# A change to a kernel

A Trainium2 kernel in raw Bass. Each change is traced through the code before it is run; then its result is given, and at the end why.

## The inputs

The reference program's inputs, by name, type and shape:

~~~text
x: float32 [8, 128, 128]
ctx_1024: float32 [8, 128, 128]
mask_Bx1xSxS2_if1: int32 [8, 1, 128, 128]
mask_BxSx1_ff1: float32 [8, 128, 1]
L0_xattn_Wv: float32 [128, 128]
L0_xattn_bv: float32 [128]
L0_xattn_Wk: float32 [128, 128]
L0_xattn_bk: float32 [128]
L0_xattn_Wq: float32 [128, 128]
L0_xattn_bq: float32 [128]
L0_xattn_Wo: float32 [128, 128]
L0_xattn_bo: float32 [128]
L0_xattn_rel_emb: float32 [128, 128]
L0_ffn_clip_x: float32 [1]
L0_ffn_clip_down: float32 [1]
L0_ffn_w_gate: float32 [352, 128]
L0_ffn_w_up: float32 [352, 128]
L0_ffn_w_down: float32 [128, 352]
L1_xattn_wq_w: float32 [128, 128]
L1_xattn_wq_b: float32 [128]
L1_xattn_wk_w: float32 [128, 128]
L1_xattn_wk_b: float32 [128]
L1_xattn_wv_w: float32 [128, 128]
L1_xattn_wv_b: float32 [128]
L1_xattn_wo_w: float32 [128, 128]
L1_xattn_wo_b: float32 [128]
L1_ffn_wqkv: float32 [2, 128, 1536]
L1_ffn_q_scale: float32 [2, 64]
L1_ffn_k_scale: float32 [2, 64]
L1_ffn_wo: float32 [2, 512, 128]
L1_ffn_ln_g: float32 [2, 128]
L1_ffn_ln_b: float32 [2, 128]
L1_ffn_w1: float32 [2, 128, 682]
L1_ffn_b1: float32 [2, 682]
L1_ffn_w2: float32 [2, 341, 128]
L1_ffn_b2: float32 [2, 128]
~~~

## The kernel

This version passes the check below. Parts that the changes do not touch are left out, as marked.

~~~python
from contextlib import ExitStack
import numpy as np
import concourse.bass as bass
from concourse import mybir
# ... lines 5 to 10 stand in the diff
P = 128
NB = 8
T = NB * P
H, D = 16, 8
G, HG = 2, 8
LH, LD = 8, 64
FT0 = (128, 128, 96)
I0 = sum(FT0)
FT1 = (128, 128, 85)
HID = sum(FT1)
QC = 8
NCH = P // QC
RING = 4
HD = 6
# ... lines 25 to 31 stand in the diff
A_WQ, A_WK, A_WV, A_WO, A_BV, A_BO, A_BQK, A_REL, A_AM, A_END = 0, 256, 512, 640, 768, 896, 1024, 1028, 1028 + 512, 1548
B_WQ, B_WK, B_WV, B_WO, B_BV, B_BO, B_BQK, B_END = 0, 128, 256, 384, 512, 640, 768, 770
Q_WG, Q_WU, Q_WD, Q_CLIP, Q_END = 0, 384, 768, 1120, 1122
F_QKV, F_WO, F_W1, F_W2, F_B1, F_B2, F_LN, F_SC, F_END = 0, 1536, 2048, 2730, 3114, 3120, 3248, 3250, 3250 + 128
# ... lines 36 to 67 left out
def build(nc, x_d, ctxT_d, maskT_d, const_d, l0_d, ffn0_d, l1_d, f_d, out_d):
    with ExitStack() as stack:
        def sb(name, shape, dt=F32):
            return stack.enter_context(nc.sbuf_tensor(name, [P, *shape], dt))
        sems = {}
        def sem(name):
            if name not in sems:
                sems[name] = stack.enter_context(nc.semaphore(name))
            return sems[name]
        X = sb("X", [NB, P])
# ... lines 78 to 80 left out
        YT = sb("YT", [T])
# ... lines 82 to 100 left out
        full = sb("full", [2 * G, T])
        rest = sb("rest", [T])
        St = sb("St", [2, 512])
        PT = sb("PT", [HG * NB * P])
# ... lines 105 to 113 left out
        lnv = sb("lnv", [NB])
        r0 = sb("r0", [NB])
        nt = sb("nt", [2, NB])
        rstd = sb("rstd", [NB])
# ... lines 118 to 124 stand in the diff
        wqT = sb("wqT", [2, I0], BF16)
# ... lines 126 to 132 stand in the diff
        pmax = sb("pmax", [2])
        gmax = sb("gmax", [2])
        asc = sb("asc", [2])
        ainv = sb("ainv", [2])
# ... lines 137 to 149 left out
        def view(base, at, *shape):
            size = int(np.prod(shape))
            names = "abcd"[:len(shape)]
            v = base[:, at:at + size]
            return v if len(shape) == 1 else v.rearrange(f"p ({' '.join(names)}) -> p {' '.join(names)}",
                                                         **dict(zip(names, shape)))
        Z = view(zv[:, :], 0, NB, P)
        VP0 = zv[:, :]
        ps = stack.enter_context(nc.psum_tensor("ps", [P, 8, 512], F32))
        St_b = St[:, :, 0:256].bitcast(BF16)
        turned_b = ps[:, 4:6, 0:256].bitcast(BF16)
        big = PT[:, :]
        HID0 = view(big, 0, 3, T)
# ... lines 163 to 168 stand in the diff
        gelu = view(big, 7168, 4, 256)
        blkf = blk[:, :, :, :, :].rearrange("p a b c d -> p (a b c d)").bitcast(F32)
        OA = full[:, 3, :].rearrange("p (j c) -> p j c", j=2)
        OU = full[:, 3, 0:512].rearrange("p (j c) -> p j c", j=2)
        PA = (view(blkf, 4096, HG, NB, P), view(big, 0, HG, NB, P))
        VPAD = view(blkf, 0, D + 1 + 2 * NB * H * (D + 1))
        kblk = view(blkf, 4096, HG, NB, P)
        R = view(blkf, 0, 2, T)
        SQ = view(blkf, 4096, T)
        T2 = view(blkf, 5120, T)
        QT = view(blkf, 6144, 2, 4, P)
        KT = view(blkf, 7168, 2, 4, P)
        VL = view(blkf, 9216, 3, LH, LD)
        LOT = full[:, 0, 0:512].rearrange("p (a b) -> p a b", a=4)
        hT = full[:, 1, :].rearrange("p (n t) -> p n t", n=NB)
        block = stack.enter_context(nc.Block())
        @block.sync
        def _(sp):
            sp.dma_start(X[:, :, :], x_d).then_inc(sem("x_in"), 16)
# ... lines 188 to 196 left out
            for done, lo, hi in ((2, 0, 4), (3, 4, 6), (4, 6, 8)):
                sp.wait_ge(sem("result"), done)
                sp.dma_start(out_d[:, lo:hi, :], Z[:, lo:hi, :]).then_inc(sem("stored"), 16)
            sp.wait_ge(sem("stored"), 48)
        @block.tensor
        def _(pe):
            mm, tr = nc.tensor.matmul, nc.tensor.transpose
            def add(out, l, r, start=False):
# ... lines 205 to 346 left out
            for m in range(2):
                for t, r in enumerate(FT0):
# ... lines 349 to 353 left out
            for t, r in enumerate(FT0):
# ... lines 355 to 366 left out
                mm(ps[:, 5, 0:P], pmax[:, k:k + 1].to_broadcast([P, P]), ident, start=True, stop=True).then_inc(sem("spread"), 1)
            pe.wait_ge(sem("wqT"), 6)
            spread_max(0)
            pe.wait_ge(sem("v"), 2)
# ... lines 371 to 377 stand in the diff
                    i = mm(ps[0:r, 2 * (u % 2) + m, :], wqT[:, m, P * t:P * t + r],
                           xq[:, 512 * c:512 * (c + 1)], start=True, stop=True)
                i.then_inc(sem("gateup"), 1)
            spread_max(1)
            unread(9, 0)
            for n in range(NB):
# ... lines 384 to 390 stand in the diff
                if n % 4 == 3:
                    i.then_inc(sem("down_ps"), 1)
            def queries1(h):
# ... lines 394 to 400 left out
                mm(ps[:, 4 + h, :], w_x1[:, B_WQ:B_WQ + P], YT[:, 512 * h:512 * (h + 1)], start=True, stop=True)\
                    .then_inc(sem("proj_ps"), 1)
            def scores1(n, c):
# ... lines 404 to 410 left out
                for g in range(G):
                    r = 64 * g
                    i = mm(ps[:, 2 * c + g, :].rearrange("p (h k) -> p h k", h=4),
                           full[r:r + 64, 2, P * n:P * (n + 1)], kblk[r:r + 64, 4 * c:4 * c + 4, n, :],
# ... lines 415 to 448 left out
            def turn_first_z():
                pe.wait_ge(sem("res_added"), 5)
                for n in range(4):
                    pe.wait_ge(sem("z_in"), n + 1)
                    i = tr(ps[:, 7, n * P:(n + 1) * P], Z[:, n, :], ident)
                i.then_inc(sem("zT_ps"), 1)
            def turn_second_z():
                pe.wait_ge(sem("lexp"), 2)
                for n in range(4, NB):
                    pe.wait_ge(sem("z_in"), n + 1)
                    i = tr(ps[:, 4, (n % 4) * P:(n % 4 + 1) * P], Z[:, n, :], ident)
                i.then_inc(sem("zT_ps"), 1)
            def turn_next_z(i, q):
                j = q % 4
                pe.wait_ge(sem("z_down"), q + 1)
                pe.wait_ge(sem("lexp"), 2 * i + 2)
                for n in range(2):
                    t = tr(ps[:, 4, P * n:P * (n + 1)], Z[:, 2 * j + n, :], ident)
# ... lines 467 to 482 left out
            def turn_qk(i):
# ... lines 484 to 486 left out
                elif i >= 2:
                    pe.wait_ge(sem("loT"), i - 1)
# ... lines 489 to 494 left out
            def score_band(i):
                if i >= 1:
                    pe.wait_ge(sem("lexp"), 2 * i)
# ... lines 498 to 509 left out
            def project_o(i):
                pe.wait_ge(sem("loT"), i + 1)
                if i >= 1:
                    pe.wait_ge(sem("z"), i)
                else:
                    pe.wait_ge(sem("res_added"), 6)
                for j in range(4):
                    m = mm(ps[:, 7, 0:P], LOT[:, j, :], w_f[:, i // NB, F_WO + P * j:F_WO + P * (j + 1)],
                           start=(j == 0), stop=(j == 3))
                m.then_inc(sem("lwo_ps"), 1)
            def turn_p(i):
                if i + 1 < 2 * NB:
                    pe.wait_ge(sem("kT"), i + 2)
                for c in range(2):
                    pe.wait_ge(sem("p_norm"), 2 * i + c + 1)
                    for j in range(4):
                        t = tr(ps[:, 5 + c, P * j:P * (j + 1)], S1[:, i % 2, P * (4 * c + j):P * (4 * c + j + 1)], ident)
                    t.then_inc(sem("pT_ps"), 1)
            def weigh(i):
                pe.wait_ge(sem("qkv_read"), i + 1)
                pe.wait_ge(sem("p_turned"), 2 * i + 2)
                for h in range(LH):
                    j, c = h // 2, h % 2
                    m = mm(ps[64 * c:64 * (c + 1), 5, P * j:P * (j + 1)], VL[:, i % 3, h, :],
                           P1[:, i % 2, P * (4 * c + j):P * (4 * c + j + 1)],
                           start=(j == 0), stop=True, skip_group_check=True)
                m.then_inc(sem("lo_ps"), 1)
            def shift_tokens(i, q):
                j = q % 4
                pe.wait_ge(sem("z"), 2 * q + 2)
                pe.wait_ge(sem("lexp"), 2 * i + 1 if i < 2 * NB else 4 * NB)
                if i >= 2 * NB:
                    pe.wait_ge(sem("yT"), 6 + q)
                mm(ps[:, 3, 0:P].rearrange("p (n e) -> p n e", n=2), const[:, C_SHIFT:C_SHIFT + P],
                   Z[:, 2 * j:2 * j + 2, 64:128], start=True, stop=True).then_inc(sem("shift_ps"), 1)
            def turn_norm(i, q):
                j = q % 4
                pe.wait_ge(sem("lexp"), 2 * i + 1 if i < 2 * NB else 4 * NB)
# ... lines 548 to 551 left out
            def hidden_third(q, t, first):
                l, j = divmod(q, 4)
                r = FT1[t]
                for m in range(2):
                    x = mm(ps[0:r, first + t, 256 * m:256 * (m + 1)],
                           w_f[:, l, F_W1 + HID * m + P * t:F_W1 + HID * m + P * t + r],
                           YT[:, 256 * j:256 * (j + 1)], start=(m == 0), stop=True, skip_group_check=True)
                x.then_inc(sem("w1_ps"), 1)
# ... lines 560 to 570 left out
            def last_hidden():
                pe.wait_ge(sem("yT"), 14)
                pe.wait_ge(sem("loT"), 2 * NB)
# ... lines 574 to 584 left out
            def down(i, q):
                l, j = divmod(q, 4)
                pe.wait_ge(sem("ghid"), 3 * q + 3)
                pe.wait_ge(sem("z"), min(i - 1, 2 * NB))
                if i > 2 * NB:
                    pe.wait_ge(sem("result"), q - 4)
                for n in range(2):
                    for t, r in enumerate(FT1):
                        m = mm(ps[:, 7, P * n:P * (n + 1)], HG_[0:r, t, P * (2 * j + n):P * (2 * j + n + 1)],
                               w_f[0:r, l, F_W2 + P * t:F_W2 + P * (t + 1)], start=(n == 0 and t == 0), stop=(t == 2),
                               skip_group_check=True)
                m.then_inc(sem("w2_ps"), 1)
# ... lines 597 to 658 left out
            def quarter_down_tile(i):
# ... lines 660 to 662 left out
                down(i, q)
                if i + 2 < 2 * NB:
                    qkv(i + 2, 2, 3)
                shift_tokens(i, q + 1)
# ... lines 667 to 675 left out
                project_o(i - 1)
                turn_p(i)
                if i + 1 < 2 * NB:
                    score_heads(i + 1)
                weigh(i)
            def quarter_hidden_tile(i):
                q = (i - 4) // 2
                if i + 2 < 2 * NB:
                    qkv(i + 2, 0, 2)
                project_o(i - 1)
                if i + 2 < 2 * NB:
                    qkv(i + 2, 2, 3)
                turn_norm(i, q)
                turn_qk(i + 1)
                pe.wait_ge(sem("yT"), 7 + q)
                score_band(i + 1)
                hidden_wait(i, q)
                for t in range(3):
                    hidden_third(q, t, 0)
# ... lines 695 to 713 stand in the diff
        @block.vector
        def _(dve):
            v = nc.vector
            done = [0]
            def step(i):
                i.then_inc(sem("dve_steps"), 1)
                done[0] += 1
            def settle():
                dve.wait_ge(sem("dve_steps"), done[0])
            def norm(k, src, dst, name, lo=0, hi=NB):
                moments(k, src, lo, hi)
                normalise(k, src, dst, name, lo, hi)
            step(v.memset(mv[:, :, 2:3], EPS))
            settle()
            def moments(k, src, lo, hi):
                for n in range(lo, hi):
                    step(v.bn_stats(stats[:, n, :], src[:, n, :]))
                settle()
                for n in range(lo, hi):
                    step(v.bn_aggr(mv[:, n, 0:2], stats[:, n, :]))
                settle()
                v.tensor_reduce(ve[:, lo:hi], mv[:, lo:hi, 1:3], AX.X, ALU.add).then_inc(sem("ln_var"), 1)
            def normalise(k, src, dst, name, lo, hi):
                dve.wait_ge(sem("ln_var"), k + 1)
                dve.wait_ge(sem("ln_root"), k + 1)
                newton(ve[:, lo:hi], r0[:, lo:hi], nt[:, :, lo:hi], rstd[:, lo:hi])
                for n in range(lo, hi):
                    v.tensor_scalar(dst[:, n, :], src[:, n, :], mv[:, n, 0:1], rstd[:, n:n + 1],
                                    ALU.subtract, ALU.mult).then_inc(sem(name), 1)
            def newton(x, r, tmp, out):
                step(v.tensor_tensor(tmp[:, 0, :], r, r, ALU.mult))
                settle()
# ... lines 746 to 770 left out
            def set_ring(c):
                g, q = c // NCH, (c % NCH) * QC
                heads = HG if c < RING - 1 else HD
                src = (part, part1)[g][:, :, :].rearrange("p b (n t o) -> p (b n) t o", n=NB, o=1)[:, :, q:q + QC, :]
                keep = const[:, C_ROWMASK:C_ROWMASK + HG].rearrange("p (x y h) -> p x y h", x=1, y=1)
                v.tensor_tensor(ring[:, c % RING, :, :, :, 0:heads].rearrange("p b n q h -> p (b n) q h"),
                                src.to_broadcast([P, 2 * NB, QC, heads]),
                                keep[:, :, :, 0:heads].to_broadcast([P, 2 * NB, QC, heads]),
                                ALU.mult).then_inc(sem("ring"), 1)
            def take_values(a):
                dve.wait_ge(sem("v_ps"), a + 1)
                for c in range(2):
                    rows = VP0[:, D + 1:].rearrange("p (n h d) -> p n h d", n=NB, h=H)
                    i = v.tensor_tensor((rows, V1)[a][:, 4 * c:4 * c + 4, :, 0:D],
                                        ps[:, (6, 0)[a] + c, :].rearrange("p (n h d) -> p n h d", n=4, h=H),
                                        (w_x[:, A_BV:A_BV + P], w_x1[:, B_BV:B_BV + P])[a].rearrange("p (o h d) -> p o h d", o=1, h=H)
                                        .to_broadcast([P, 4, H, D]), ALU.add)
# ... lines 788 to 790 left out
            def divide(g, c):
# ... lines 792 to 797 left out
                settle()
                step(v.tensor_tensor(r, r, w_x[:, A_AM + 4 * c:A_AM + 4 * c + 4].rearrange("p (n o) -> p n o", o=1)
                                     .to_broadcast([P, 4, HG]), ALU.mult))
                settle()
                for k in range(2):
                    out = O[:, 4 * c:4 * c + 4, 64 * g:64 * (g + 1)].rearrange("p n (j k d) -> p n j k d", k=2, d=D)
                    i = v.tensor_tensor(out[:, :, :, k, :], o[:, :, k, 0:D].rearrange("p (n j) d -> p n j d", n=4),
                                        halves[:, :, k:k + 1].rearrange("p (n j) o -> p n j o", n=4).to_broadcast([P, 4, 4, D]),
                                        ALU.mult)
# ... lines 807 to 809 left out
            def add_projection(a, c):
                dve.wait_ge(sem("bias_added"), a + 1)
                dve.wait_ge(sem("wo_ps"), 2 * a + c + 1)
                x = X[:, 4 * c:4 * c + 4, :]
# ... lines 814 to 830 stand in the diff
                i = v.tensor_scalar(kblk[:, h, :, :], full[:, 0, :].rearrange("p (n t) -> p n t", n=NB),
                                    const[:, C_ROWMASK + h:C_ROWMASK + h + 1], None, ALU.mult)
                if h < HG - 1:
                    step(i)
                else:
                    i.then_inc(sem("key_blocks"), 1)
            def quantise_weight(k):
                if k == 0:
                    dve.wait_ge(sem("ffn0_in"), 16)
                r = P if k == 6 else FT0[k % 3]
                src = w_f0[:, Q_WD:Q_WD + I0] if k == 6 else w_f0[0:r, Q_WG + P * k:Q_WG + P * (k + 1)]
                out = wd_i[:, :] if k == 6 else wq_i[0:r, k // 3, k % 3, :]
                tmp = wtmp if k == 6 else wtmp[0:r, 0:P]
                sc, inv = wsc[0:r, k:k + 1], winv[0:r, k:k + 1]
                step(v.tensor_reduce(sc, src, AX.X, ALU.max, apply_absolute_value=True))
                settle()
                step(v.tensor_scalar(sc, sc, 1.0 / QMAX, None, ALU.mult))
                settle()
# ... lines 849 to 855 stand in the diff
            dve.wait_ge(sem("x_in"), 16)
            norm(0, X, Y, "y")
            dve.wait_ge(sem("const_in"), 16)
            step(v.tensor_copy(ident_b[:, :], ident))
            step(v.tensor_scalar(negid_b[:, :], ident, -1.0, None, ALU.mult))
# ... lines 861 to 866 left out
            step(v.tensor_tensor(rest[:, 0:512], rel, flat(relU), ALU.subtract))
            settle()
            step(v.tensor_copy(flat(relW), rest[:, 0:512]))
            settle()
            v.tensor_tensor(flat(relX[64:128]), rest[64:128, 0:512], flat(relW[64:128]), ALU.subtract).then_inc(sem("st_set"), 1)
            dve.wait_ge(sem("mask_in"), 16)
            v.tensor_scalar(pen_b[:, :, :].rearrange("p n q -> p (n q)"), maskT, 0, MASKED,
                            ALU.is_equal, ALU.mult).then_inc(sem("penalties"), 1)
# ... lines 875 to 877 left out
            step(v.scalar_tensor_tensor(rest[:, :], two(0), w_x[:, A_BQK + 2:A_BQK + 3], stU[:, 0, :], ALU.add, ALU.subtract))
            settle()
            step(v.tensor_copy(stW[:, 0, :], rest[:, :]))
            settle()
            v.tensor_tensor(stX[64:128, 0, :], rest[64:128, :], stW[64:128, 0, :], ALU.subtract).then_inc(sem("st_set"), 1)
            dve.wait_ge(sem("proj"), 2)
            dve.wait_ge(sem("st_set"), 2)
            v.scalar_tensor_tensor(rest[:, :], two(2), w_x[:, A_BQK:A_BQK + 1], high_b, ALU.add, ALU.subtract)\
# ... lines 886 to 898 left out
            for c in range(G * NCH):
# ... lines 900 to 904 left out
                v.tensor_reduce(mneg[:, c % 2, :], turned_b[:, c % 2, :].rearrange("p (j k) -> p j k", j=4),
                                AX.X, ALU.max).then_inc(sem("chunk_max"), 1)
# ... lines 907 to 921 left out
                if c == NCH + 1:
                    dve.wait_ge(sem("clip_exp"), 1)
                    step(v.tensor_scalar(sig[:, :], clipe[:, :], 1.0, None, ALU.add))
                    settle()
# ... lines 926 to 936 left out
            moments(1, X, 0, 4)
            normalise(1, X, Y, "y", 0, 4)
            add_projection(0, 1)
            moments(2, X, 4, NB)
            take_values(1)
            normalise(2, X, Y, "y", 4, NB)
# ... lines 943 to 945 left out
            settle()
            v.tensor_tensor(pmax[:, 0:1], ymax[:, 0:1], ymax[:, 1:2], ALU.max).then_inc(sem("pmax"), 1)
            def activation_scale(k):
                dve.wait_ge(sem("spread"), k + 1)
                step(v.tensor_reduce(gmax[:, k:k + 1], ps[:, 5, 0:P], AX.X, ALU.max))
                settle()
                step(v.tensor_scalar(asc[:, k:k + 1], gmax[:, k:k + 1], sig[:, k:k + 1], 1.0 / QMAX, ALU.mult, ALU.mult))
                settle()
                step(v.reciprocal(ainv[:, k:k + 1], asc[:, k:k + 1]))
                settle()
# ... lines 956 to 962 stand in the diff
                key_block(h)
            for u in range(6):
                c, t, r = u // 3, u % 3, FT0[u % 3]
                h = HID0[0:r, t, 512 * c:512 * (c + 1)]
                dve.wait_ge(sem("silu"), u + 1)
                v.scalar_tensor_tensor(h, ps[0:r, 2 * (u % 2) + 1, :], gusc[0:r, 3 + t:4 + t], silu[0:r, u % 2, :],
                                       ALU.mult, ALU.mult).then_inc(sem("hid"), 1)
                dve.wait_ge(sem("hid"), u + 1)
                step(v.tensor_reduce(hmax[0:r, u:u + 1], h, AX.X, ALU.max, apply_absolute_value=True))
            settle()
            v.tensor_reduce(pmax[:, 1:2], hmax[:, :], AX.X, ALU.max).then_inc(sem("pmax"), 1)
# ... lines 974 to 981 stand in the diff
                x = X[:, 4 * c:4 * c + 4, :]
                step(v.scalar_tensor_tensor(t, ps[:, 6 + c, :].rearrange("p (n e) -> p n e", n=4), asc[:, 1:2],
                                            sdrow[:, :].rearrange("p (o e) -> p o e", o=1).to_broadcast([P, 4, P]),
                                            ALU.mult, ALU.mult))
                settle()
                v.tensor_tensor(x, t, x, ALU.add).then_inc(sem("res_added"), 1)
                dve.wait_ge(sem("res_added"), 3 + c)
            add_feed_forward(0)
            moments(3, X, 0, 4)
            normalise(3, X, Y, "y", 0, 4)
            add_feed_forward(1)
            moments(4, X, 4, NB)
            normalise(4, X, Y, "y", 4, NB)
            def divide_batch(n):
# ... lines 996 to 999 left out
                settle()
                v.tensor_tensor(O[:, n, :].rearrange("p (k x d) -> p x k d", k=2, d=D), o[:, :, :, 0:D],
                                r.rearrange("p x (k o) -> p x k o", o=1).to_broadcast([P, H // 2, 2, D]),
                                ALU.mult).then_inc(sem("o_norm"), 1)
            for u in range(G * NB):
                s = ps[:, 2 * (u % 2):2 * (u % 2) + 2, :].rearrange("p b (h k) -> p (b h) k", k=P)
                dve.wait_ge(sem("scores1"), u + 1)
                step(v.tensor_reduce(m1[:, u % 2, :], s, AX.X, ALU.max))
                if u == 12:
                    add_projection(1, 0)
                    moments(5, X, 0, 4)
                settle()
                if u >= 2:
                    dve.wait_ge(sem("turned1"), 2 * (u - 1))
                v.tensor_tensor(S1[:, u % 2, :].rearrange("p (h k) -> p h k", h=HG), s,
                                m1[:, u % 2, :].rearrange("p (h o) -> p h o", o=1).to_broadcast([P, HG, P]),
                                ALU.subtract).then_inc(sem("less_max"), 1)
# ... lines 1017 to 1023 left out
            def rotate(i):
# ... lines 1025 to 1041 left out
            def sum_squares(i):
                dve.wait_ge(sem("squared"), i + 1)
                step(v.tensor_reduce(ss_floor[:, :, 0], SQ.rearrange("p (h j) -> p h j", j=LD), AX.X, ALU.add))
                settle()
                v.tensor_reduce(ss[:, :], ss_floor[:, :, :], AX.X, ALU.max).then_inc(sem("ss"), 1)
            def unit_norm(i):
                dve.wait_ge(sem("root"), i + 1)
                dve.wait_ge(sem("pair_sum"), i + 1)
                newton(ss[:, :], lr0[:, :], lnt, lr[:, :])
                r = R[:, i % 2, :].rearrange("p (h j) -> p h j", j=LD)
                v.tensor_tensor(r, r, lr[:, :].rearrange("p (h o) -> p h o", o=1).to_broadcast([P, 2 * LH, LD]),
                                ALU.mult).then_inc(sem("rope"), 1)
            def largest(i):
                dve.wait_ge(sem("lscores"), i + 1)
                if i >= 2:
                    dve.wait_ge(sem("lexp"), 2 * (i - 1))
                v.tensor_reduce(lneg[:, i % 2, :], ps[:, 3:5, :].rearrange("p b (h k) -> p (b h) k", k=P),
                                AX.X, ALU.max, negate=True).then_inc(sem("lmax"), 1)
            def add_output(i):
                n = i % NB
                dve.wait_ge(sem("lwo_ps"), i + 1)
                if i >= NB:
                    dve.wait_ge(sem("z_down"), n // 2 + 1)
                v.tensor_tensor(Z[:, n, :], ps[:, 7, 0:P], Z[:, n, :], ALU.add).then_inc(sem("z"), 1)
            def normalise_p(i, c):
                dve.wait_ge(sem("lexp"), 2 * i + c + 1)
                r = lrec[:, 4 * c:4 * c + 4]
                step(v.reciprocal(r, lsum[:, i % 2, 4 * c:4 * c + 4]))
                settle()
                p = S1[:, i % 2, 512 * c:512 * (c + 1)].rearrange("p (h k) -> p h k", h=4)
                v.tensor_tensor(p, p, r.rearrange("p (h o) -> p h o", o=1).to_broadcast([P, 4, P]), ALU.mult)\
                    .then_inc(sem("p_norm"), 1)
            def gate_third(q, t):
# ... lines 1075 to 1077 left out
                v.scalar_tensor_tensor(HG_[0:r, t, 256 * j:256 * (j + 1)], ps[0:r, t + 4 * (q == 7), 0:256],
                                       w_f[0:r, l, F_B1 + t:F_B1 + t + 1], gelu[0:r, (3 * q + t) % 4, :],
                                       ALU.add, ALU.mult).then_inc(sem("ghid"), 1)
            def gate(q):
                for t in range(3):
                    gate_third(q, t)
            def add_down(q):
                j = q % 4
                dve.wait_ge(sem("z_bias"), q + 1)
                dve.wait_ge(sem("w2_ps"), q + 1)
                z = Z[:, 2 * j:2 * j + 2, :]
                v.tensor_tensor(z, ps[:, 7, 0:256].rearrange("p (n e) -> p n e", n=2), z, ALU.add)\
                    .then_inc(sem("z_down") if q < 4 else sem("result"), 1)
            def quarter_moments(q):
                dve.wait_ge(sem("halves"), q + 1)
                moments(7 + q, O, 2 * (q % 4), 2 * (q % 4) + 2)
            def quarter_rows(q):
                normalise(7 + q, O, Y, "y", 2 * (q % 4), 2 * (q % 4) + 2)
            rotate(0)
            sum_squares(0)
            divide_batch(4)
            unit_norm(0)
            divide_batch(5)
            rotate(1)
            sum_squares(1)
            largest(0)
            divide_batch(6)
            unit_norm(1)
            for i in range(4):
                if i >= 1:
                    largest(i)
                if i == 0:
# ... lines 1110 to 1119 stand in the diff
                    add_projection(1, 1)
                    moments(6, X, 4, NB)
                if i >= 1:
                    add_output(i - 1)
                if i == 3:
                    quarter_moments(0)
            for i in range(4, 2 * NB, 2):
                largest(i)
                unit_norm(i + 1)
                quarter_rows((i - 4) // 2)
                if i + 2 < 2 * NB:
                    rotate(i + 2)
                    sum_squares(i + 2)
# ... lines 1133 to 1157 stand in the diff
            add_down(7)
        @block.scalar
        def _(act):
            a = nc.scalar.activation
            done = [0]
            def step(i):
                i.then_inc(sem("act_steps"), 1)
                done[0] += 1
            def settle():
                act.wait_ge(sem("act_steps"), done[0])
            def root(x, tmp, out, name):
                step(a(tmp, x, ACT.Ln))
                settle()
                a(out, tmp, ACT.Exp, scale=-0.5).then_inc(sem(name), 1)
            def norm_root(k):
                if k == 0:
                    lo, hi = 0, NB
                elif k < 7:
                    lo, hi = 4 - 4 * (k % 2), 8 - 4 * (k % 2)
                else:
                    lo, hi = 2 * ((k - 7) % 4), 2 * ((k - 7) % 4) + 2
                act.wait_ge(sem("ln_var"), k + 1)
                root(ve[:, lo:hi], lnv[:, lo:hi], r0[:, lo:hi], "ln_root")
            def take_projection(k, w, slot, bank, bias, first=None):
                act.wait_ge(sem("proj_ps"), k + 1)
                src = ps[:, bank:bank + 2, :].rearrange("p b c -> p (b c)")
                if first is not None:
                    step(a(first, src, ACT.Identity, bias=w[:, bias:bias + 1]))
                a(full[:, slot, :], src, ACT.Identity, bias=w[:, bias:bias + 1]).then_inc(sem("proj"), 1)
            def take_norm(k, scale=1.0, bias=0.0):
# ... lines 1188 to 1195 left out
            roots = "natural_log_exp_and_others"
# ... lines 1197 to 1200 left out
            a(relX[0:64], relU[0:64], ACT.Copy).then_inc(sem("lower"), 1)
            act.wait_ge(sem("proj_ps"), 1)
            a(stU[:, 0, :], ps[:, 0:2, :].rearrange("p b c -> p (b c)"), ACT.Identity,
              bias=w_x[:, A_BQK + 2:A_BQK + 3]).then_inc(sem("proj"), 1)
            take_norm(0)
            act.wait_ge(sem("proj_ps"), 2)
            a(high_b, ps[:, 2:4, :].rearrange("p b c -> p (b c)"), ACT.Identity,
              bias=w_x[:, A_BQK:A_BQK + 1]).then_inc(sem("proj"), 1)
            act.wait_ge(sem("proj"), 2)
            a(part[64:128, 1, :], high_b[64:128, :], ACT.Copy).then_inc(sem("query_high"), 1)
            a(stX[0:64, 0, :], stU[0:64, 0, :], ACT.Copy).then_inc(sem("lower"), 1)
            take_projection(2, w_x, 1, 4, A_BQK + 3, stU[:, 1, :])
            take_projection(3, w_x, 3, 2, A_BQK + 1)
            def take_outputs(g, c):
                act.wait_ge(sem("o_ps"), 2 * g + c + 1)
                a(OA[:, c, :], ps[:, 6 + c, :], ACT.Copy).then_inc(sem("oa_taken"), 1)
            def set_ring_ends(c):
# ... lines 1218 to 1220 left out
                src = (part, part1)[g][:, :, :].rearrange("p b (n t) -> p (b n) t", n=NB)[:, :, q:q + QC]
# ... lines 1222 to 1228 left out
            for i in range(G * NCH + 2):
# ... lines 1230 to 1232 left out
                if i < G * NCH:
# ... lines 1234 to 1236 left out
                    a(St_b[:, i % 2, :], ps[:, i % 4, :], ACT.Copy).then_inc(sem("st_copied"), 1)
# ... lines 1238 to 1251 left out
            for m in range(2):
                a(wqT[:, m, :], ps[:, 4, 192 * m:192 * m + I0 // 2].bitcast(BF16), ACT.Copy).then_inc(sem("wqT"), 1)
            take_output(0, 1)
            norm_root(1)
            act.wait_ge(sem("wqT_ps"), 2)
            for t, r in enumerate(FT0):
                a(wdT[0:r, t, :], ps[0:r, 5, 64 * t:64 * (t + 1)].bitcast(BF16), ACT.Copy).then_inc(sem("wqT"), 1)
            norm_root(2)
# ... lines 1260 to 1269 stand in the diff
                act.wait_ge(sem("gateup"), u + 1)
                if u >= 2:
                    act.wait_ge(sem("hid"), u - 1)
# ... lines 1273 to 1282 stand in the diff
                a(YT[:, 512 * c:512 * (c + 1)], ps[:, 6 + c, :], ACT.Identity, bias=0.0, scale=1.0).then_inc(sem("yT"), 1)
                act.wait_ge(sem("proj_ps"), 6 + c)
                a(full[:, 2, 512 * c:512 * (c + 1)], ps[:, 4 + c, :], ACT.Identity, bias=w_x1[:, B_BQK:B_BQK + 1])\
                    .then_inc(sem("proj"), 1)
            def take_turned_z(h):
                act.wait_ge(sem("zT_ps"), h + 1)
                z = ps[:, (7, 4)[h], :].rearrange("p (n t) -> p n t", n=4)
                step(a(hT[0:64, 4 * h:4 * h + 4, :], z[0:64], ACT.Copy))
                a(hT[64:128, 4 * h:4 * h + 4, 1:P], z[64:128, :, 0:P - 1], ACT.Copy).then_inc(sem("zT"), 1)
            def take_next_z(q):
# ... lines 1293 to 1295 left out
                step(a(hT[0:64, 2 * j:2 * j + 2, :], z[0:64], ACT.Copy))
                a(hT[64:128, 2 * j:2 * j + 2, 1:P], z[64:128, :, 0:P - 1], ACT.Copy).then_inc(sem("zT"), 1)
            def square(i):
                act.wait_ge(sem("qk_ps"), i + 1)
                if i >= 1:
                    act.wait_ge(sem("ss"), i)
                a(SQ, ps[:, 0:2, :].rearrange("p b c -> p (b c)"), ACT.Square).then_inc(sem("squared"), 1)
            def take_v(i):
                act.wait_ge(sem("v_tile_ps"), i + 1)
                if i >= 3:
                    act.wait_ge(sem("lo_ps"), i - 2)
                a(VL[:, i % 3, :, 0:LD], ps[:, 2, :].rearrange("p (h d) -> p h d", h=LH), ACT.Copy)\
                    .then_inc(sem("qkv_read"), 1)
            def head_root(i):
                act.wait_ge(sem("ss"), i + 1)
                root(ss[:, :], lss[:, :], lr0[:, :], "root")
            def take_turned_o(i):
                act.wait_ge(sem("lo_ps"), i + 1)
                if i >= 1:
                    act.wait_ge(sem("lwo_ps"), i)
                a(LOT, ps[:, 5, :].rearrange("p (j t) -> p j t", j=4), ACT.Copy).then_inc(sem("loT"), 1)
            def take_turned_qk(i):
                act.wait_ge(sem("qkT_ps"), i + 1)
                if i >= 2:
                    act.wait_ge(sem("lscores"), i - 1)
                step(a(QT[:, i % 2, :, :], ps[:, 5, :].rearrange("p (j t) -> p j t", j=4), ACT.Copy))
                a(KT[:, i % 2, :, :], ps[:, 6, :].rearrange("p (j k) -> p j k", j=4), ACT.Copy).then_inc(sem("kT"), 1)
            def exponential_half(i, c):
                act.wait_ge(sem("lmax"), i + 1)
                if i >= 2:
                    act.wait_ge(sem("pT_ps"), 2 * (i - 1))
                for j in range(4):
                    k = 4 * c + j
                    e = a(S1[:, i % 2, P * k:P * (k + 1)], ps[:, 3 + c, P * j:P * (j + 1)], ACT.Exp,
                          bias=lneg[:, i % 2, k:k + 1], accum_out=lsum[:, i % 2, k:k + 1])
                e.then_inc(sem("lexp"), 1)
            def exponential(i):
                exponential_half(i, 0)
                exponential_half(i, 1)
            def take_turned_p(i):
                for c in range(2):
                    act.wait_ge(sem("pT_ps"), 2 * i + c + 1)
                    if i >= 2:
                        act.wait_ge(sem("lo_ps"), i - 1)
                    a(P1[:, i % 2, 512 * c:512 * (c + 1)], ps[:, 5 + c, :], ACT.Copy).then_inc(sem("p_turned"), 1)
            def take_lower_half(q):
                j = q % 4
                act.wait_ge(sem("z"), 2 * q + 2)
                step(a(O[:, 2 * j:2 * j + 2, 0:64], Z[:, 2 * j:2 * j + 2, 0:64], ACT.Copy))
            def take_shifted_half(q):
                j = q % 4
                settle()
                act.wait_ge(sem("shift_ps"), q + 1)
                a(O[:, 2 * j:2 * j + 2, 64:128], ps[:, 3, 0:P].rearrange("p (n e) -> p n e", n=2), ACT.Copy)\
                    .then_inc(sem("halves"), 1)
# ... lines 1351 to 1355 left out
            def take_gelu(q):
                l = q // 4
                for t, r in enumerate(FT1):
                    u = 3 * q + t
                    act.wait_ge(sem("w1_ps"), u + 1)
                    if u >= 4:
                        act.wait_ge(sem("ghid"), u - 3)
                    a(gelu[0:r, u % 4, :], ps[0:r, t + 4 * (q == 7), 256:512], ACT.Gelu,
                      bias=w_f[0:r, l, F_B1 + 3 + t:F_B1 + 4 + t]).then_inc(sem("gelu"), 1)
            def take_batch(n):
# ... lines 1366 to 1368 left out
                a(OU[:, n % 2, :], ps[:, 6, 0:2 * P], ACT.Copy).then_inc(sem("o_taken"), 1)
            U = G * NB
            for u in range(U + 1):
                if u >= 1:
                    w = u - 1
                    for c in range(2):
# ... lines 1375 to 1377 left out
                        a(P1[:, w % 2, 512 * c:512 * (c + 1)], ps[:, 4 + c, :], ACT.Copy).then_inc(sem("pt1"), 1)
                if u == 11:
                    take_output(1, 0)
                if u == 12:
                    norm_root(5)
# ... lines 1383 to 1385 left out
                if u == 15:
                    act.wait_ge(sem("scores1"), G * NB)
                    square(0)
# ... lines 1389 to 1393 left out
                if u == 16:
                    take_v(0)
            head_root(0)
            square(1)
            take_v(1)
            take_batch(7)
            take_turned_qk(0)
            head_root(1)
# ... lines 1402 to 1410 stand in the diff
                    take_output(1, 1)
                if i == 1:
                    take_turned_z(1)
                if i == 3:
                    take_lower_half(0)
                    take_shifted_half(0)
                take_v(i + 2)
                take_turned_p(i)
                head_root(i + 2)
                if i == 3:
                    norm_root(7)
            for i in range(4, 2 * NB, 2):
                q, more = (i - 4) // 2, i + 2 < 2 * NB
                take_turned_o(i - 1)
                exponential_half(i, 0)
                if more:
                    square(i + 2)
                exponential_half(i, 1)
                take_quarter_norm(q)
# ... lines 1430 to 1462 stand in the diff
            take_gelu(6)
            take_gelu(7)
        @block.gpsimd
        def _(pool):
# ... lines 1467 to 1472 left out
            def add_bias(k, bo, y):
                pool.wait_ge(sem("y"), y)
                g_.tensor_tensor(X[:, :, :], X[:, :, :], row(bo), ALU.add).then_inc(sem("bias_added"), 1)
# ... lines 1476 to 1492 left out
            for l in range(2):
                sc = w_f[:, l, F_SC:F_SC + P].rearrange("p (s j) -> p s j", s=2)
                g_.tensor_tensor(tabs[:, l, 0, :, :], rot[:, 0], sc, ALU.mult).then_inc(sem("pool_steps"), 1)
# ... lines 1496 to 1499 left out
            def sum_pairs(i):
                pool.wait_ge(sem("rotated"), i + 1)
                g_.tensor_tensor(R[:, i % 2, :], R[:, i % 2, :], T2, ALU.add).then_inc(sem("pair_sum"), 1)
# ... lines 1503 to 1549 left out
~~~

## The check

Each version is built for the chip and then run in the instruction-level simulator with its race detector on. The run must end, and the outputs must be finite and agree with the reference within bounds. A version can fail by a data race, a semaphore race, a deadlock, NaN or inf, wrong values, a read of memory that it has not written, or a refusal by the build. The simulator fills memory that was never written with NaN and refuses most reads of bytes that still belong to an earlier tile. The race detector takes semaphore waits and drains, with what follows from them, as order. Queue order serves between TensorE's matmuls and transposes, except in the row-tile case below; on another engine it does not order a compute instruction's write after an earlier compute instruction's read, whatever the distance. It also counts as data races, when nothing orders them, two engines on one PSUM bank and 32-partition quadrant, reads included; two matmuls from different row tiles of one tiling mode into one bank and quadrant; and two Pool instructions in which different Q7 cores both read or both write the same 16 partitions, the cores being counted from each operand's start partition. A wait on an engine's compute instruction covers its earlier compute instructions. Most reads of SBUF or PSUM bytes last written under another tensor's name are refused, padding included.

## Change 1, to the kernel above

~~~diff
--- before.py
+++ after.py
@@ -5,6 +5,7 @@
 F32 = mybir.dt.float32
 BF16 = mybir.dt.bfloat16
 I32 = mybir.dt.int32
+I8 = mybir.dt.int8
 ALU = mybir.AluOpType
 ACT = mybir.ActivationFunctionType
 AX = mybir.AxisListType
@@ -25,7 +26,6 @@
 EPS = 1e-5
 MASKED = -float(2 ** 66)
 BANDED = -float(2 ** 100)
-MAGIC = 12582912.0
 QMAX = 127.0
 SOFT = 1.0 / float(np.sqrt(np.float32(D)))
 C_IDENT, C_SHIFT, C_BAND, C_ROWMASK, C_ROT, C_END = 0, 128, 256, 384, 392, 392 + 256
@@ -118,7 +118,6 @@
         w_x1 = rest[:, 0:B_END]
         V1 = st3[:, :, :, :].rearrange("p k g t -> p (k g t)").bitcast(F32)[:, 0:NB * H * (D + 1)]\
             .rearrange("p (n h d) -> p n h d", n=NB, h=H)
-        less_magic = sb("less_magic", [1])
         ymax = sb("ymax", [2])
         wq_i = sb("wq_i", [2, 3, P], BF16)
         wd_i = sb("wd_i", [I0], BF16)
@@ -126,7 +125,7 @@
         wdT = sb("wdT", [3, P], BF16)
         wsc = sb("wsc", [7])
         winv = sb("winv", [7])
-        wtmp = full[:, 2, 0:I0]
+        wtmp = full[:, 2, 0:I0 // 4].bitcast(I8)
         gusc = sb("gusc", [6])
         clipe = sb("clipe", [2])
         sig = sb("sig", [2])
@@ -163,6 +162,7 @@
         hq = view(big, 3072, 1536).bitcast(BF16).rearrange("p (a b) -> p a b", a=3)
         xq = view(big, 4608, 512).bitcast(BF16)
         silu = view(big, 5120, 2, 512)
+        int8 = view(big, 5120, 768).bitcast(I8).rearrange("p (u c) -> p u c", u=6)
         S1 = view(big, 0, 2, T)
         P1 = view(big, 2048, 2, T)
         HG_ = view(big, 4096, 3, T)
@@ -371,7 +371,7 @@
             for u in range(6):
                 c, t, r = u // 3, u % 3, FT0[u % 3]
                 if t == 0:
-                    pe.wait_ge(sem("xq"), c + 1)
+                    pe.wait_ge(sem("xq") if c == 0 else sem("xq_last"), 1)
                 if u >= 2:
                     pe.wait_ge(sem("hid"), u - 1)
                 for m in range(2):
@@ -384,7 +384,8 @@
                 if n % 4 == 0:
                     if n == 4:
                         unread(2, 0)
-                    pe.wait_ge(sem("hq"), 3 * (n // 4 + 1))
+                    pe.wait_ge(sem("hq"), 2 * (n // 4 + 1))
+                    pe.wait_ge(sem("hq_last"), n // 4 + 1)
                 for t, r in enumerate(FT0):
                     i = mm(ps[:, 6 + n // 4, (n % 4) * P:(n % 4 + 1) * P], hq[0:r, t, P * n:P * (n + 1)],
                            wdT[0:r, t, :], start=(n % 4 == 0 and t == 0), stop=(t == 2), skip_group_check=True)
@@ -695,19 +696,26 @@
                 turn_p(i)
                 score_heads(i + 1)
                 weigh(i)
-            for i in range(4, 2 * NB, 2):
+            for i in range(4, 2 * NB - 2, 2):
                 quarter_hidden_tile(i)
                 quarter_down_tile(i + 1)
+            quarter_hidden_tile(2 * NB - 2)
+            shift_tokens(2 * NB - 1, 6)
+            pe.wait_ge(sem("loT"), 2 * NB - 1)
+            turn_p(2 * NB - 1)
+            project_o(2 * NB - 2)
+            weigh(2 * NB - 1)
             pe.wait_ge(sem("halves"), 7)
             turn_norm(16, 6)
+            project_o(2 * NB - 1)
+            shift_tokens(17, 7)
+            down(17, 5)
             hidden_wait(16, 6)
             hidden_third(6, 0, 0)
-            project_o(2 * NB - 1)
-            shift_tokens(17, 7)
             hidden_third(6, 1, 0)
-            hidden_third(6, 2, 0)
             pe.wait_ge(sem("halves"), 8)
             turn_norm(18, 7)
+            hidden_third(6, 2, 0)
             last_hidden()
             down(17, 6)
             last_down()
@@ -814,17 +822,10 @@
                 v.tensor_tensor(x, ps[:, (2 + c, 7)[a], :].rearrange("p (n e) -> p n e", n=4), x, ALU.add)\
                     .then_inc(sem("res_added"), 1)
                 dve.wait_ge(sem("res_added"), 4 * a + c + 1)
-            def quantise(src, inv, tmp, out, name=None):
-                step(v.tensor_scalar(tmp, src, inv, MAGIC, ALU.mult, ALU.add))
-                settle()
-                step(v.tensor_scalar(tmp, tmp, MAGIC - QMAX - 1.0, MAGIC + QMAX, ALU.max, ALU.min))
-                settle()
-                i = v.tensor_scalar(out, tmp, MAGIC, None, ALU.subtract)
-                i.then_inc(sem(name), 1) if name else step(i)
-            def quantise_raw(src, inv, tmp, name):
-                step(v.tensor_scalar(tmp, src, inv, MAGIC, ALU.mult, ALU.add))
-                settle()
-                v.tensor_scalar(tmp, tmp, MAGIC - QMAX - 1.0, MAGIC + QMAX, ALU.max, ALU.min).then_inc(sem(name), 1)
+            def quantise(src, inv, tmp, out, name):
+                step(v.tensor_scalar(tmp, src, inv, None, ALU.mult))
+                settle()
+                v.tensor_copy(out, tmp).then_inc(sem(name), 1)
             def key_block(h):
                 if h == 0:
                     dve.wait_ge(sem("proj"), 5)
@@ -849,7 +850,6 @@
                 step(v.reciprocal(inv, sc))
                 settle()
                 quantise(src, inv, tmp, out, "wq")
-            step(v.memset(less_magic[:, :], -MAGIC))
             step(v.memset(wsc[:, :], 1.0))
             step(v.memset(ss_floor[:, :, :], 1e-24))
             step(v.memset(hmax[:, :], 0.0))
@@ -956,7 +956,9 @@
             activation_scale(0)
             for c in range(2):
                 dve.wait_ge(sem("yT"), 3 + c)
-                quantise_raw(YT[:, 512 * c:512 * (c + 1)], ainv[:, 0:1], YT[:, 512 * c:512 * (c + 1)], "xq_raw")
+                v.tensor_scalar(int8[:, c, :], YT[:, 512 * c:512 * (c + 1)], ainv[:, 0:1], None, ALU.mult).then_inc(sem("x_int8"), 1)
+            dve.wait_ge(sem("x_int8"), 2)
+            v.tensor_copy(xq[:, 512:1024], int8[:, 1, :]).then_inc(sem("xq_last"), 1)
             v.tensor_scalar(gusc[:, :], wsc[:, 0:6], asc[:, 0:1], None, ALU.mult).then_inc(sem("gu_scale"), 1)
             dve.wait_ge(sem("gu_scale"), 1)
             for h in range(5, HG):
@@ -974,8 +976,10 @@
             activation_scale(1)
             for c in range(2):
                 for t, r in enumerate(FT0):
-                    quantise_raw(HID0[0:r, t, 512 * c:512 * (c + 1)], ainv[0:r, 1:2],
-                                 HID0[0:r, t, 512 * c:512 * (c + 1)], "hq_raw")
+                    v.tensor_scalar(int8[0:r, 3 * c + t, :], HID0[0:r, t, 512 * c:512 * (c + 1)], ainv[0:r, 1:2], None, ALU.mult)\
+                        .then_inc(sem("h_int8"), 1)
+                dve.wait_ge(sem("h_int8"), 3 * c + 3)
+                v.tensor_copy(hq[0:r, 2, 512 * c:512 * (c + 1)], int8[0:r, 3 * c + 2, :]).then_inc(sem("hq_last"), 1)
             def add_feed_forward(c):
                 dve.wait_ge(sem("down_ps"), c + 1)
                 t = St[:, c, :].rearrange("p (n e) -> p n e", n=4)
@@ -1110,10 +1114,10 @@
                     divide_batch(7)
                 if i >= 1:
                     unit_norm(i + 1)
+                if i == 1:
+                    normalise(6, X, Z, "z_in", 4, NB)
                 normalise_p(i, 0)
                 normalise_p(i, 1)
-                if i == 1:
-                    normalise(6, X, Z, "z_in", 4, NB)
                 rotate(i + 2)
                 sum_squares(i + 2)
                 if i == 0:
@@ -1133,25 +1137,31 @@
                 add_output(i - 1)
                 normalise_p(i, 0)
                 normalise_p(i, 1)
+                if i + 2 == 2 * NB:
+                    break
                 i, q = i + 1, (i - 4) // 2
                 for t in range(3):
                     gate_third(q, t)
                 largest(i)
-                if i + 1 < 2 * NB:
-                    unit_norm(i + 1)
+                unit_norm(i + 1)
                 normalise_p(i, 0)
                 normalise_p(i, 1)
                 add_down(q)
-                if i + 2 < 2 * NB:
-                    rotate(i + 2)
+                rotate(i + 2)
                 quarter_moments(q + 1)
-                if i + 2 < 2 * NB:
-                    sum_squares(i + 2)
+                sum_squares(i + 2)
                 add_output(i - 1)
+            largest(2 * NB - 1)
+            normalise_p(2 * NB - 1, 0)
+            normalise_p(2 * NB - 1, 1)
+            quarter_moments(6)
+            add_output(2 * NB - 2)
             quarter_rows(6)
             add_output(2 * NB - 1)
+            gate(5)
             quarter_moments(7)
             quarter_rows(7)
+            add_down(5)
             gate(6)
             gate(7)
             add_down(6)
@@ -1260,10 +1270,8 @@
             a(sdrow[:, :], ps[:, 5, 192:192 + P], ACT.Copy).then_inc(sem("wqT"), 1)
             take_norm(1)
             nc.scalar.preload_act_table(ACT.Silu)
-            for c in range(2):
-                act.wait_ge(sem("xq_raw"), c + 1)
-                a(xq[:, 512 * c:512 * (c + 1)], YT[:, 512 * c:512 * (c + 1)], ACT.Identity, bias=less_magic[:, :])\
-                    .then_inc(sem("xq"), 1)
+            act.wait_ge(sem("x_int8"), 1)
+            a(xq[:, 0:512], int8[:, 0, :], ACT.Copy).then_inc(sem("xq"), 1)
             act.wait_ge(sem("gu_scale"), 1)
             for u in range(6):
                 t, r = u % 3, FT0[u % 3]
@@ -1273,10 +1281,9 @@
                 a(silu[0:r, u % 2, :], ps[0:r, 2 * (u % 2), :], ACT.Silu, scale=gusc[0:r, t:t + 1]).then_inc(sem("silu"), 1)
             nc.scalar.preload_act_table_set(roots)
             for c in range(2):
-                for t, r in enumerate(FT0):
-                    act.wait_ge(sem("hq_raw"), 3 * c + t + 1)
-                    a(hq[0:r, t, 512 * c:512 * (c + 1)], HID0[0:r, t, 512 * c:512 * (c + 1)], ACT.Identity,
-                      bias=less_magic[0:r, :]).then_inc(sem("hq"), 1)
+                for t in range(2):
+                    act.wait_ge(sem("h_int8"), 3 * c + t + 1)
+                    a(hq[:, t, 512 * c:512 * (c + 1)], int8[:, 3 * c + t, :], ACT.Copy).then_inc(sem("hq"), 1)
             for c in range(2):
                 norm_root(3 + c)
                 act.wait_ge(sem("yT_ps"), 5 + c)
@@ -1402,9 +1409,9 @@
             for i in range(4):
                 if i >= 1:
                     take_turned_o(i - 1)
-                exponential(i)
                 if i == 1:
                     norm_root(6)
+                exponential(i)
                 square(i + 2)
                 take_turned_qk(i + 1)
                 if i == 0:
@@ -1430,33 +1437,41 @@
                 if more:
                     take_v(i + 2)
                 take_turned_qk(i + 1)
-                if more:
-                    head_root(i + 2)
+                if not more:
+                    break
+                head_root(i + 2)
                 nc.scalar.preload_act_table(ACT.Gelu)
                 take_gelu(q)
                 take_turned_p(i)
                 nc.scalar.preload_act_table_set(roots)
                 i = i + 1
                 exponential(i)
-                if more:
-                    square(i + 2)
+                square(i + 2)
                 take_turned_o(i - 1)
                 take_lower_half(q + 1)
                 take_shifted_half(q + 1)
                 if q < 4:
                     take_next_z(q)
-                if i + 1 < 2 * NB:
-                    take_turned_qk(i + 1)
-                if more:
-                    take_v(i + 2)
+                take_turned_qk(i + 1)
+                take_v(i + 2)
                 take_turned_p(i)
                 norm_root(8 + q)
-                if more:
-                    head_root(i + 2)
+                head_root(i + 2)
+            take_turned_p(2 * NB - 2)
+            exponential_half(2 * NB - 1, 0)
+            take_turned_o(2 * NB - 2)
+            exponential_half(2 * NB - 1, 1)
+            take_lower_half(6)
+            take_shifted_half(6)
+            take_turned_p(2 * NB - 1)
+            norm_root(13)
+            take_turned_o(2 * NB - 1)
+            nc.scalar.preload_act_table(ACT.Gelu)
+            take_gelu(5)
             take_quarter_norm(6)
-            take_turned_o(2 * NB - 1)
             take_lower_half(7)
             take_shifted_half(7)
+            nc.scalar.preload_act_table_set(roots)
             norm_root(14)
             nc.scalar.preload_act_table(ACT.Gelu)
             take_quarter_norm(7)
~~~

### Trace

1. The diff, in order.
 - `I8` is added, and `MAGIC` and `less_magic` go.
 - `wtmp` becomes an int8 view of `full[:, 2, 0:88]`.
 - `int8` is a new view of `PT` words 5120..5887 (6 slots of 512 bytes) over `silu`.
 - PE waits on `xq`/`xq_last` and `hq`/`hq_last`.
 - The PE tail is rebuilt after tile 14; `down(17, 5)` replaces `down(15, 5)`.
 - `quantise` becomes a scale to int8 plus a copy; `x_int8` and `h_int8` are new.
 - `normalise(6...)` on DVE and `norm_root(6)` on ACT move earlier.
 - The DVE and ACT tails break at i=14 and are rewritten, with gelu/gate 5 later.

2. `wtmp`. 88 words are 352 bytes, which fits k=6 (I0=352); k<6 uses 128. `tensor_scalar` is a `step`, `settle()` precedes `tensor_copy(out, tmp)`, and the next k runs a reduce and a `settle()` before rewriting `tmp`. That wait covers the earlier copy, so write-after-read is ordered. The bytes stay in tensor `full`.

3. `int8` against `PT`'s earlier users. `PA[1]` covers words 0..8191, read by PE in the first attention. Could DVE write slot 0 too soon? `add_projection(0, 1)` has waited `wo_ps` 2, issued after the attention matmuls those projections consume, and the Trainium skill says matmuls complete in program order. Closed.

4. `xq`. DVE writes `int8[:, 0]` and `int8[:, 1]`, waits `x_int8` 2, copies slot 1 to `xq[:, 512:1024]` with `xq_last`, then issues the instruction that raises `gu_scale`. ACT waits `x_int8` 1, copies slot 0, then waits `gu_scale` 1. The first `silu` write covers words 5120..5631, hence both slots. Slot 1's read is before `gu_scale` on DVE, so it is covered. Slot 0's read is ACT's own and queue order does not serve; but ACT waits `gateup` 1, and PE raises that after `xq` 1, which ACT's copy raised. Both halves close. PE at u=0 waits `xq` 1 and at u=3 `xq_last` 1, each reachable.

5. `hq`. After `hid` 6 and `spread` 2, DVE rewrites slots 0..5. `silu` was written by ACT before `silu` 6 and read by DVE before `hid` 6, so nothing remains open. c=0: `h_int8` reaches 3, DVE copies rows 0:96 of t=2. c=1: 6. ACT waits 1,2 and 4,5 and raises `hq` to 2, then 4. PE at n=0 waits `hq` 2 and `hq_last` 1; at n=4, 4 and 2. All rows read were written (t<2 has 128 rows, t=2 reads 96). `hq` is words 3072..4607, disjoint from `HID0` (0..3071) and `int8`. Later ACT waits (`ln_var` 4) replace the lost wait on the sixth value.

6. Values. The old code clamped to -128..127 after adding `MAGIC`. `asc` carries `sig`, a sigmoid-like factor, so quotients may exceed 127 and the new path depends on the float-to-int8 write rounding to nearest and saturating. The Trainium skill does not say how that write rounds or saturates. Nothing printed contradicts it: int8 extremes equal the old clamp exactly. This stays a residual doubt. Every integer in that range is exact in bf16.

7. Norm 6. At i=1 ACT runs `take_turned_o(0)`, then `norm_root(6)` waiting `ln_var` 7, raised by DVE's `moments(6...)` at i=0. DVE at i=1 does `largest(1)`, `unit_norm(2)`, `normalise(6)` waiting `ln_root` 7. `lmax` 2 is given before that, so `exponential(1)` can follow. No cycle; `Z[4:8]` still lies in `zv`, whose first-attention PE reads were long covered by `wo_ps`.

8. Loop ends. On ACT, i=13 is the last second half: `square(15)`, `take_v(15)`, `head_root(15)` all occur. On DVE `rotate(15)` and `sum_squares(15)` occur at i=13 and `unit_norm(15)` at i=14, before the break. No index is skipped or repeated.

9. Start of the PE tail. After `weigh(14)`, `shift_tokens(15, 6)` waits `z` 14 (`add_output(13)`) and `lexp` 31. ACT reaches `exponential_half(15, 0)` after `take_turned_p(14)`, which needs only `turn_p(14)`; DVE's `largest(15)` needs `score_heads(15)`, issued earlier. Bank 3 is then free, while ACT's second half reads bank 4. Next PE waits `loT` 15, that is `take_turned_o(14)` has read bank 5; `turn_p(15)` may overwrite 5, and bank 6 was read before `p_turned` 30, which `weigh(14)` awaited. ACT's `take_turned_o(14)` needs `lo_ps` 15 and `lwo_ps` 14, both already issued.

10. Bank 7. `project_o(14)` waits `z` 14, so `add_output(13)` has read it. `project_o(15)` waits `z` 15. `down(17, 5)` waits `ghid` 18, `z` 16 and `result` 1 (`add_down(4)`). `down(17, 6)` waits `result` 2 (`add_down(5)`). Each write has its reader ahead.

11. Is there a cycle around gelu 5? ACT: `norm_root(13)`, `take_turned_o(15)`, `take_gelu(5)` (`ghid` 12..14, all from gate 4 or earlier; `w1_ps` 16..18 from tile 14), `take_quarter_norm(6)`. DVE: `quarter_moments(6)` (`halves` 7), `add_output(14)`, `quarter_rows(6)`, `add_output(15)`, `gate(5)`. PE: `weigh(15)`, `turn_norm(16, 6)`, `project_o(15)`, `shift_tokens(17, 7)` waiting `z` 16 and `yT` 13, `down(17, 5)` waiting `ghid` 18. ACT's `yT` 13 needs only the turned rows. Then `shift_ps` 8 feeds `halves` 8, `quarter_moments(7)`, `norm_root(14)`, `quarter_rows(7)`, `add_down(5)`. Every wait points backward.

12. Banks 0..2 hold quarter 5's hidden values longer. `hidden_third(6, 0, 0)` overwrites bank 0 only after `down(17, 5)` has seen `ghid` 18, so both ACT and DVE readers of quarter 5 are done. Bank 3: turned rows 6 are read before `yT` 13, the shift before `halves` 8. `last_hidden` uses banks 4..6 behind `loT` 16 and `lexp` 32. The bodies of `hidden_wait`, the Pool bias and `take_quarter_norm` are left out; the printed waits suffice for the orders claimed.

13. Activation sets: the break comes before the Gelu preload, so the tail exponentials and `norm_root(13)` use `roots`; `roots` is reloaded before `norm_root(14)`, and Gelu after it. The Trainium skill lists copies as filler in every set.

14. Weighing. No unordered access, cycle or unwritten read was found. The riskiest new access is the first `silu` write over int8 slots 0 and 1, closed by `act.wait_ge(sem("gu_scale"), 1)` together with `gateup`. The main remaining doubt is int8 rounding and saturation, which would show as wrong values. The forecast is a pass.

Verdict before the run: it passes the check (chance of passing: 82 in 100).

### Result

The version failed with a data race.

~~~text
PsumBankConflict: PSUM bank conflict (core 0): PE WRITE(ps) and the earlier Activation READ(ps) both use PSUM bank 4, partitions 0-31, and nothing orders them: the earlier instruction is Activation instruction #272 and engine PE is only synchronized with Activation instructions through #264.
Prior Instruction I-6074 : ACT Activation out=[dt.float32@PT_set+1920:[[8192, 128], [1, 128]], dt.float32@lsum_set+15:[[16, 128], [1, 1]]] in=[dt.float32@ps_set+2432:[[4096, 128], [1, 128]], dt.float32@lneg_set+15:[[16, 128], [1, 1]], 1, 0] func=ActivationFunctionType.Exp  update:S[lexp]++1
Current Instruction I-3008 :  PE Matmult wait:S[z_in]>=5 out=[dt.float32@ps_set+2048:[[4096, 128], [1, 128]]] in=[dt.float32@const_set:[[648, 128], [1, 128]], dt.float32@zv_set+512:[[2313, 128], [1, 128]]] start_tensor_calc=True stop_tensor_calc=True is_transpose=True tile_size=(128, 128) tile_position=(0, 0) 
~~~

## Trying a fix

The PE write at `ps` word 2048 with `z_in` >= 5 is the first transpose of `turn_second_z` into bank 4. The Activation read at word 2432 with `lneg` word 15 is `exponential_half(1, 1)`, j=3, the fourth `lexp`. The transpose waits only `lexp` 2, which covers `exponential(0)`. Before the change DVE ran `normalise_p(1, 1)`, which waits `lexp` 4, ahead of `normalise(6, X, Z, "z_in", 4, NB)`, so `z_in` 5 carried that order. Moving that normalise ahead of both `normalise_p` calls set the race off; step 7 checked only for cycles. A repair has to order all of `exponential(1)` before the bank 4 write. Waiting `lexp` 4 in `turn_second_z` supplies it and keeps the earlier norm; `turn_next_z` already waits `lexp` itself.

~~~diff
--- before.py
+++ after.py
@@ -455,5 +455,5 @@
                 i.then_inc(sem("zT_ps"), 1)
             def turn_second_z():
-                pe.wait_ge(sem("lexp"), 2)
+                pe.wait_ge(sem("lexp"), 4)
                 for n in range(4, NB):
                     pe.wait_ge(sem("z_in"), n + 1)
~~~

Count 4 is raised by the very read in the message, so both bank 4 halves are ordered. No new cycle should arise: the old `z_in` 5 already required `lexp` 4 at this same place, and `norm_root(6)`, now ahead of `exponential(1)`, needs only `moments(6, X, 4, NB)` from i=0. The rebuilt tail has not been shown clean by this run, and int8 rounding could still give wrong values; the printed tail waits look complete, so a pass is likely. Chance of passing: 83 in 100.

The patched version passed the check.

The run confirms the order by `lexp` 4; the patched version was not run on a chip. The patch cures the fault, adding no more order than the old `z_in` 5 carried, and gives up nothing of the change. The cause omits the needed move of `norm_root(6)`. Step 7 did not check "only for cycles": it also said "`Z[4:8]` still lies in `zv`". "Both bank 4 halves" is false: c=0 reads bank 3. The try's view of the tail also rests on lines that are left out, the body of `hidden_wait` among them.

## Why change 1 failed

Before the change two paths protected bank 4, and either alone was enough. DVE ran `normalise(6, X, Z, "z_in", 4, NB)` after `normalise_p(1, 1)`, which waits `lexp` 4. ACT ran `exponential(i)` before `norm_root(6)`, whose `ln_root` 7 that same normalise awaits, and a wait on an engine's compute instruction covers its earlier compute instructions. Had only the DVE line moved, the second path would still have ordered the bank.

The change moves both lines ahead, so the latest ACT work that `z_in` 5 now covers is `norm_root(6)`, which precedes the exponentials of tile 1.

The deciding rule, in the check and in the PSUM page of the Trainium skill, is that two engines on one bank and quadrant need ordering. The result on a chip could be wrong as well: the page gives `PSUM_COLLISION` and wrong reads, and a transpose landing first would replace scores still to be exponentiated.

The trace in hindsight. Step 7 examined the right hunk but asked only whether it deadlocks and whether the bytes of `Z` were free. It assumed that moving `norm_root(6)` and `normalise(6)` earlier mattered only to their own waits and to the bytes they write. It never followed `z_in` to its consumer, `turn_second_z()`, which writes bank 4.

The printed code pointed to the fault, though the place where PE calls `turn_second_z()` is left out. `largest(1)` precedes the normalise and needs tile 1's scores in banks 3 and 4, so those scores are already there when `z_in` 5 rises, and the diff shows `exponential(i)` moved behind `norm_root(6)`. The wait in `turn_second_z()` names only tile 0's count, so the order for tile 1 had to come through `z_in`, unless a PE wait ahead of the call gave it; the message shows that none did.

Step 14's "No unordered access" is therefore false. The rounding doubt of step 6 caused no failure in the simulator: the patched version keeps that path and passes. The simulator pass does not settle how the chip rounds.

To carry over. When a producer is moved ahead of other work or waits on its queue, follow its semaphore to each consumer and check whether that consumer relied on it to cover the reads and writes that the overtaken work made or the overtaken waits covered. For PSUM this goes by bank and quadrant.
